# A change to a kernel

A Trainium2 kernel in raw Bass. Each change is traced through the code before it is run; then its result is given, and at the end why.

## The inputs

From the reference program:

~~~python
kernel_name = 'mk_dlrm_tower_d1_rec_r8_82cdd1'
~~~

The reference program's inputs, by name, type and shape:

~~~text
r_dense_x: float32 [2048, 128]
ids: int32 [2048, 26]
tbl_0: float32 [1250, 128]
tbl_1: float32 [1250, 128]
tbl_2: float32 [1250, 128]
tbl_3: float32 [12500, 128]
tbl_4: float32 [1250, 128]
tbl_5: float32 [12500, 128]
tbl_6: float32 [1000, 128]
tbl_7: float32 [125000, 128]
tbl_8: float32 [12500, 128]
tbl_9: float32 [12500, 128]
tbl_10: float32 [12500, 128]
tbl_11: float32 [1000, 128]
tbl_12: float32 [1000, 128]
tbl_13: float32 [1250, 128]
tbl_14: float32 [1000, 128]
tbl_15: float32 [1000, 128]
tbl_16: float32 [12500, 128]
tbl_17: float32 [1000, 128]
tbl_18: float32 [12500, 128]
tbl_19: float32 [12500, 128]
tbl_20: float32 [1250, 128]
tbl_21: float32 [1000, 128]
tbl_22: float32 [1250, 128]
tbl_23: float32 [1250, 128]
tbl_24: float32 [1000, 128]
tbl_25: float32 [1000, 128]
W_top1: float32 [479, 512]
b_top1: float32 [512]
W_top2: float32 [512, 256]
b_top2: float32 [256]
W_top3: float32 [256, 1]
~~~

## The kernel

This version passes the check below. Lines that stand in the diff are not repeated here, as marked.

~~~python
from contextlib import ExitStack
import concourse.bass as bass
import numpy as np
from concourse import mybir
B, D, F = 2048, 128, 27
SIZES = [1250, 1250, 1250, 12500, 1250, 12500, 1000, 125000, 12500, 12500, 12500, 1000, 1000,
         1250, 1000, 1000, 12500, 1000, 12500, 12500, 1250, 1000, 1250, 1250, 1000, 1000]
P = 128
NB, TL, Q, G = 8, 2, 4, 32
C = B // NB
ROWS = 125
NT = 10
RESIDENT = sorted(range(26), key=lambda f: SIZES[f])[:NT]
# ... lines 14 to 20 stand in the diff
STAGES, UNIT = 5, 8 * D
TABLE_UNITS = [(j, c, min(8, CHUNKS[j] - c)) for j in range(NT) for c in range(0, CHUNKS[j], 8)]
UNITS_UPTO = [sum(1 for u in TABLE_UNITS if u[0] <= j) for j in range(NT)]
NU = len(TABLE_UNITS)
W_UNITS = 3
IDB = 5
H1, H2 = 512, 256
PAIRS = F * (F - 1) // 2
# ... lines 29 to 34 stand in the diff
    return flat
def w1_order():
    def row(a, b):
# ... lines 38 to 45 stand in the diff
    with ExitStack() as ctx:
        def sb(name, shape, dt=fp32):
            return ctx.enter_context(nc.sbuf_tensor(name, shape, dt))
        def ps(name, shape, dt=fp32):
            return ctx.enter_context(nc.psum_tensor(name, shape, dt))
        def sem(name):
            return ctx.enter_context(nc.semaphore(name))
        ident = sb("ident", [P, P])
        ones = sb("ones", [P, 1])
        rowid = {n: sb(f"rowid{n}", [P, n]) for n in sorted(set(CHUNKS))}
        ids_all = sb("ids_all", [P, NB, TL, NG], i32)
# ... lines 57 to 63 stand in the diff
        zc = sb("zc", [P, F, TL * G])
# ... lines 65 to 71 stand in the diff
        dense_hi, dense_lo = (sb(n, [P, C], f32r) for n in ("dense_hi", "dense_lo"))
# ... lines 73 to 111 stand in the diff
        unit_loaded = [sem(f"unit_loaded{i}") for i in range(STAGES)]
        weights_loaded = sem("weights_loaded")
        hi_ready = sem("hi_ready")
        lo_ready = sem("lo_ready")
        onehot_ready = sem("onehot_ready")
        onehot_used = sem("onehot_used")
        picked_copied = sem("picked_copied")
        rows_transposed, transposed_copied = sem("rows_transposed"), sem("transposed_copied")
        products_ready, products_copied = sem("products_ready"), sem("products_copied")
        dense_hi_ready, dense_lo_ready = sem("dense_hi_ready"), sem("dense_lo_ready")
        z_hi_ready, z_lo_ready = ([sem(f"{n}{k}") for k in range(ZC)] for n in ("z_hi_ready", "z_lo_ready"))
# ... lines 123 to 129 stand in the diff
        l3_full, y_ready = sem("l3_full"), sem("y_ready")
        y_stored = sem("y_stored")
        PAIR = NT // 2
        TU = (NG + 3) // 4
        TSIZE = [min(4, NG - 4 * u) for u in range(TU)]
        GS = 16
# ... lines 136 to 163 stand in the diff
        @block.sync
        def _(sp):
            def load_dense(b):
                sp.dma_start(dense_x[:, :], dense_t[:, bass.ds(b * C, C)]).then_inc(dense_loaded, 16)
            def load_idb(b, j):
                sp.dma_start(idb[:, j % IDB, :], col_ids[j, bass.ds(b * C, C)].partition_broadcast(P)).then_inc(idb_loaded[j % IDB], 16)
            def stage_free(i):
                if i >= STAGES:
                    sp.wait_ge(hi_ready, i - STAGES + 1)
                    sp.wait_ge(lo_ready, i - STAGES + 1)
            def load_unit(i):
                j, c, n = TABLE_UNITS[i]
                stage_free(i)
                src = tables[RESIDENT[j]].rearrange("(p c) d -> p (c d)", c=CHUNKS[j])
                for rows_ in (slice(0, 112), slice(112, ROWS)):
                    sp.dma_start(stage[rows_, i % STAGES, 0:n * D],
                                 src[rows_, c * D:(c + n) * D]).then_inc(unit_loaded[i % STAGES], 16)
            sp.dma_start(ids_all[:, 0, :, :], row_ids[:, 0]).then_inc(ids0_loaded, 16)
            load_idb(0, 0)
            load_unit(0)
            for j in range(1, IDB):
                load_idb(0, j)
                load_unit(j)
            load_dense(0)
            sp.dma_start(ids_all[:, 1:NB, :, :], row_ids[:, 1:NB]).then_inc(ids_loaded, 16)
# ... lines 189 to 209 stand in the diff
                sp.dma_start(y[bass.ds(b * C, C), :].rearrange("s o -> o s"), ys[:, :]).then_inc(y_stored, 16)
            def exchange(b):
                if early(b, 1):
                    sp.wait_ge(hi_ready, NU + W_UNITS)
                    sp.wait_ge(lo_ready, NU + W_UNITS)
                else:
                    sp.wait_ge(z_lo_ready[ZC - 1], b)
                for t in range(TL) if last_block(b) else [TL - 1]:
                    sp.wait_ge(products_copied, g_use(b, t, GU - 1) + 1)
                    first, n = (t * G, G) if last_block(b) else (0, TL * G)
                    for q in range(Q):
                        c = q * TL * G + first
                        sp.dma_start(scratch.rearrange("(i j) c -> i j c", j=F)[:, :, c:c + n],
                                     zc[32 * q:32 * q + F, :, first:first + n]).then_inc(scratch_written, 16)
                sp.wait_ge(scratch_written, (b + (TL if last_block(b) else 1)) * Q * 16)
                base = scratch[0:1, :].offset
                for k in range(ZC):
                    n = min(ZI, F - 1 - ZI * k)
                    src = bass.AP(scratch.tensor, base + (28 * ZI * k + 1) * C, [[28 * C, n], [C, ZD], [1, C]])
                    sp.dma_start(z[0:n * ZD, k, :], src).then_inc(z_loaded[k], 16)
                src = bass.AP(scratch.tensor, base + 14 * C, [[28 * C, ZD], [1, C]])
# ... lines 231 to 241 stand in the diff
                sp.wait_ge(dense_hi_ready, b)
                sp.wait_ge(dense_lo_ready, b)
                load_dense(b)
            early_idb(1)
            next_dense(1)
            exchange(0)
            with sp.Fori(1, NB - 1) as b:
                late_idb(b)
                early_idb(b + 1)
                next_dense(b + 1)
                exchange(b)
                store_y(b - 1)
            late_idb(NB - 1)
            exchange(NB - 1)
            store_y(NB - 2)
            store_y(NB - 1)
            sp.wait_ge(y_stored, NB * 16)
        @block.gpsimd
        def _(pool):
            def gather(b, t):
                for k, f in enumerate(GATHERED):
                    if k % 4 == 0 and b > 0:
                        pool.wait_ge(rows_transposed, (b - 1) * TL * TU + t * TU + k // 4 + 1)
                    pool.indirect_dma_start(
                        out=rows[:, t, k, :], out_offset=None, in_=tables[f],
                        in_offset=bass.IndirectOffsetOnAxis(ap=ids_all[:, b, t, k:k + 1], axis=0),
                    ).then_inc(gathered[t][k // 4], 16)
            pool.memset(ident[:, :], 0.0).then_inc(memset_done, 1)
            for n in rowid:
                pool.iota(rowid[n][:, :], pattern=[[1, n]], base=0, channel_multiplier=n,
                          allow_small_or_imprecise_dtypes=True).then_inc(consts_ready, 1)
            pool.wait_ge(memset_done, 1)
            pool.affine_select(out=ident[:, :], in_=ident[:, :], compare_op=ALU.not_equal, fill=1.0,
                               base=0, pattern=[[-1, P]], channel_multiplier=1).then_inc(consts_ready, 1)
            pool.wait_ge(ids0_loaded, 16)
            for t in range(TL):
                gather(0, t)
            pool.wait_ge(ids_loaded, 16)
            for b in range(1, NB):
                for t in range(TL):
                    gather(b, t)
        @block.tensor
        def _(pe):
            def pick_rows(b, j):
                if j == 0 and not early(b, 1):
                    pe.wait_ge(picked_copied, b * PAIR)
                if j == 0 and not early(b, 2):
                    pe.wait_ge(y_ready, b - 1)
                if j % 2 == 0 and j >= 4:
                    pe.wait_ge(picked_copied, b * PAIR + j // 2 - 1)
                if early(b, 1):
# ... lines 293 to 304 stand in the diff
                if not early(n, 2):
                    pe.wait_ge(transposed_copied, n - 1)
                for f in range(4 * u, 4 * u + TSIZE[u]):
# ... lines 308 to 376 stand in the diff
                                                start=(i == 0), stop=(i == H2 // P - 1))
                else:
                    pe.wait_ge(terms_ready, b + 1)
                    nc.tensor.matmul(l3_bank[:, 0:C], ones_r[:, :], terms_lo[:, :], start=True, stop=False)
                    last = nc.tensor.matmul(l3_bank[:, 0:C], ones_r[:, :], terms_hi[:, :], start=False, stop=True)
                last.then_inc(l3_full, 1)
            pe.wait_ge(banks_cleared, len(gram))
# ... lines 384 to 422 stand in the diff
                    last = nc.scalar.copy(out, src[:, :, :, t, :, :])
                last.then_inc(picked_copied, 1)
            def copy_transposed(b, t, u):
                act.wait_ge(rows_transposed, (b * TL + t) * TU + u + 1)
                nf = TSIZE[u]
                nc.scalar.copy(feature(t, NT + 4 * u, nf),
                               ring_t[(t * TU + u) % 2][:, 0:nf * P].rearrange("d (f s e) -> d f s e", f=nf, e=2)).then_inc(transposed_copied, 1)
            def table_hi(i):
                j, c, n = TABLE_UNITS[i]
                act.wait_ge(unit_loaded[i % STAGES], 32 * (i // STAGES + 1))
                nc.scalar.copy(tab_hi[0:ROWS, FIRST[j] + c:FIRST[j] + c + n, :].rearrange("p c d -> p (c d)"),
                               stage[0:ROWS, i % STAGES, 0:n * D]).then_inc(hi_ready, 1)
            def weight_hi(part):
                i = NU + part
# ... lines 437 to 459 stand in the diff
                for k in range(ZC):
                    act.wait_ge(z_loaded[k], (b + 1) * ZDMAS[k] * 16)
                    nc.scalar.copy(z_hi[0:ZROWS, k, :], z[0:ZROWS, k, :]).then_inc(z_hi_ready[k], 1)
            def round_dense(b):
                act.wait_ge(dense_loaded, (b + 1) * 16)
# ... lines 465 to 479 stand in the diff
                if not early(b, 1):
                    act.wait_ge(y_stored, b * 16)
                nc.scalar.copy(ys[0:1, :], l3_bank[:, 0:C]).then_inc(y_ready, 1)
            def copy_dense(b):
                act.wait_ge(dense_loaded, (b + 1) * 16)
                if not early(b, 1):
                    act.wait_ge(products_ready, b * TL * GU)
# ... lines 487 to 505 stand in the diff
                    step(0, i - 1)
            round_dense(0)
# ... lines 508 to 549 stand in the diff
                                        ALU.subtract).then_inc(dense_lo_ready, 1)
            def round_z(b, k):
                dve.wait_ge(z_loaded[k], (b + 1) * ZDMAS[k] * 16)
                nc.vector.tensor_copy(z_hi[0:ZROWS, k, :], z[0:ZROWS, k, :]).then_inc(z_hi_ready[k], 1)
            def z_rest(b, k):
# ... lines 555 to 570 stand in the diff
                dve.wait_ge(h2_scaled, b + 1)
                nc.vector.scalar_tensor_tensor(h2[:, 0, :], h2[:, 1, :], w3s[:, 1:2], h2[:, 0, :],
                                               ALU.mult, ALU.add).then_inc(h2_summed, 1)
                dve.wait_ge(h2_summed, b + 1)
                nc.vector.tensor_copy(terms_hi[:, :], h2[:, 0, :]).then_inc(terms_hi_ready, 1)
                dve.wait_ge(terms_hi_ready, b + 1)
                nc.vector.tensor_tensor(terms_lo[:, :], h2[:, 0, :], terms_hi[:, :].bitcast(fp32),
                                        ALU.subtract).then_inc(terms_ready, 1)
            def table_lo(i):
                j, c, n = TABLE_UNITS[i]
                dve.wait_ge(hi_ready, i + 1)
                hi, lo = (x[0:ROWS, FIRST[j] + c:FIRST[j] + c + n, :].rearrange("p c d -> p (c d)") for x in (tab_hi, tab_lo))
                nc.vector.tensor_tensor(lo, stage[0:ROWS, i % STAGES, 0:n * D], hi.bitcast(fp32), ALU.subtract).then_inc(lo_ready, 1)
            def weight_lo(part):
                i = NU + part
# ... lines 586 to 592 stand in the diff
                    w2_parts = (x[:, :, :].rearrange("p k n -> p (k n)") for x in (w2_lo, w2_hi))
                    last = nc.vector.tensor_tensor(next(w2_parts), stage[:, i % STAGES, :], next(w2_parts).bitcast(fp32), ALU.subtract)
                last.then_inc(lo_ready, 1)
            for bank in gram:
                nc.vector.memset(bank[:, :], 0.0).then_inc(banks_cleared, 1)
            nc.vector.memset(ones[:, :], 1.0).then_inc(ones_set, 1)
# ... lines 599 to 604 stand in the diff
                table_lo(i)
                if 1 <= i < NT:
                    compare_table(0, i)
# ... lines 608 to 642 stand in the diff
    nc = _bacc.Bacc("TRN2", target_bir_lowering=False, num_devices=1)
    arrays, args = {}, {}
    def give(name, a):
        a = np.ascontiguousarray(a)
        arrays[f"in_{name}"] = a
        args[name] = nc.dram_tensor(f"in_{name}", a.shape, mybir.dt.from_np(a.dtype), kind="ExternalInput").ap()
        return args[name]
    tables = [give(f"tbl_{f}", inputs[f"tbl_{f}"]) for f in range(26)]
    dense_t = give("r_dense_x", np.asarray(inputs["r_dense_x"]).T)
# ... lines 652 to 661 stand in the diff
~~~

## The check

Each version is built for the chip and then run in the instruction-level simulator with its race detector on. The run must end, and the outputs must be finite and agree with the reference within bounds. A version can fail by a data race, a semaphore race, a deadlock, NaN or inf, wrong values, a read of memory that it has not written, or a refusal by the build. The simulator fills memory that was never written with NaN and refuses most reads of bytes that still belong to an earlier tile. The race detector takes semaphore waits and drains, with what follows from them, as order. Queue order serves between TensorE's matmuls and transposes, except in the row-tile case below; on another engine it does not order a compute instruction's write after an earlier compute instruction's read, whatever the distance. It also counts as data races, when nothing orders them, two engines on one PSUM bank and 32-partition quadrant, reads included; two matmuls from different row tiles of one tiling mode into one bank and quadrant; and two Pool instructions in which different Q7 cores both read or both write the same 16 partitions, the cores being counted from each operand's start partition. A wait on an engine's compute instruction covers its earlier compute instructions. Most reads of SBUF or PSUM bytes last written under another tensor's name are refused, padding included.

## Change 1, to the kernel above

~~~diff
--- before.py
+++ after.py
@@ -14,7 +14,7 @@
 CHUNKS = [SIZES[f] // ROWS for f in RESIDENT]
 FIRST = [sum(CHUNKS[:j]) for j in range(NT + 1)]
 KCH = FIRST[NT]
-SLOTS = 16
+WIDE = 4
 GATHERED = [f for f in range(26) if f not in RESIDENT]
 NG = len(GATHERED)
 ORDER = RESIDENT + GATHERED + [26]
@@ -29,6 +29,7 @@
 ZI, ZD = 9, 13
 ZROWS = ZI * ZD
 ZC = PAIRS // ZROWS
+KROWS = [ZROWS] * (ZC - 1) + [ZROWS + 1, D]
 def pair_rows():
     flat = [28 * i + d for i in range(F - 1) for d in range(1, ZD + 1)]
     flat += [28 * i + 14 for i in range(PAIRS - len(flat))]
@@ -38,8 +39,8 @@
         a, b = min(a, b), max(a, b)
         return a * (F - 1) - a * (a - 1) // 2 + b - a - 1
     rows = [row(ORDER[r // F], ORDER[r % F]) for r in pair_rows()]
-    return np.array(rows + list(range(PAIRS, PAIRS + D)))
-def build(nc, dense_t, row_ids, col_ids, tables, w1, b1, w2, b2, w3, y):
+    return np.array(rows)
+def build(nc, dense_t, row_ids, col_ids, tables, w1, w2, b2, w3, y):
     fp32, f32r, i32 = mybir.dt.float32, mybir.dt.float32r, mybir.dt.int32
     ALU, ACT = mybir.AluOpType, mybir.ActivationFunctionType
     scratch = nc.dram_tensor("scratch", (F * F, C), fp32, kind="Internal").ap()
@@ -57,7 +58,7 @@
         idb = sb("idb", [P, IDB, C], i32)
         tab_hi = sb("tab_hi", [P, KCH, D], f32r)
         tab_lo = sb("tab_lo", [P, KCH, D], f32r)
-        onehot = sb("onehot", [P, SLOTS, C], f32r)
+        onehot = sb("onehot", [P, 18, C], f32r)
         rows = sb("rows", [P, TL, NG, D])
         dense_x = sb("dense_x", [P, C])
         et = sb("et", [P, TL, P // 2, F, 2])
@@ -65,7 +66,6 @@
         shared = nc.sbuf_base
         z = sb("z", [P, ZC, C])
         z_hi, z_lo = (sb(n, [P, ZC, C], f32r) for n in ("z_hi", "z_lo"))
-        h1 = sb("h1", [P, 2, C])
         h1_hi, h1_lo = (sb(n, [P, H1 // P, C], f32r) for n in ("h1_hi", "h1_lo"))
         h2 = sb("h2", [P, H2 // P, C])
         stage = nc.alloc_sbuf_tensor_at("stage", [P, STAGES, UNIT], fp32, offset=shared)
@@ -73,39 +73,40 @@
         w1_hi, w1_lo = (sb(n, [P, ZC + 1, H1], f32r) for n in ("w1_hi", "w1_lo"))
         w2_hi, w2_lo = (sb(n, [P, H1 // P, H2], f32r) for n in ("w2_hi", "w2_lo"))
         w3s = sb("w3s", [P, H2 // P])
-        b1s = sb("b1s", [P, H1 // P])
         b2s = sb("b2s", [P, H2 // P])
         terms_hi, terms_lo = (sb(n, [P, C], f32r) for n in ("terms_hi", "terms_lo"))
         ones_r = sb("ones_r", [P, 1], f32r)
         ys = sb("ys", [1, C])
         ring_t = [ps(f"ring_t{i}", [P, 512]) for i in range(2)]
         ring_m = [ps(f"ring_m{i}", [P, 512]) for i in range(2)]
-        gram = [ps(f"gram{i}", [P, 512]) for i in range(4)]
+        gram = [ps(f"gram{i}", [P, 512]) for i in range(2)]
+        mlp = ps("mlp", [P, 512])
+        numbers = ps("numbers", [P, sum(rowid), WIDE])
         l3_bank = ring_m[0][0:1, :]
-        def g_bank(k):
-            return gram[k]
         def last_block(b):
             return isinstance(b, int) and b == NB - 1
         L1_UNITS, L2_UNITS = H1 // P, H2 // P
-        def h1_parts(b):
-            return [[o] for o in range(L1_UNITS)] if at_end(b) else [[0, 1], [2, 3]]
-        def at_end(b):
-            return isinstance(b, int) and b >= NB - 2
         def l1_out(b, o):
-            if at_end(b):
-                banks = [g_bank(2), g_bank(3), *ring_t] if last_block(b) else [*ring_t, *ring_m]
-                return banks[o][:, 0:C]
-            return g_bank(2 + o // 2)[:, (o % 2) * C:(o % 2 + 1) * C]
+            banks = [*gram, *ring_t] if last_block(b) else [*gram, *gram]
+            return banks[o][:, 0:C]
         def l2_out(b, o):
-            if at_end(b):
-                banks = [ring_m[1], g_bank(0)] if last_block(b) else [g_bank(0), g_bank(1)]
-                return banks[o][:, 0:C]
-            return ring_m[1][:, o * C:(o + 1) * C]
+            if last_block(b):
+                return [ring_m[1], mlp][o][:, 0:C]
+            return mlp[:, o * C:(o + 1) * C]
+        def unit_slots(i):
+            j, c, n = TABLE_UNITS[i]
+            first = 16 if c else 8 * (j % 2)
+            return onehot[0:ROWS, first:first + n, :]
+        def unit_used_before(b, i):
+            if i >= 2 and i < NT:
+                return b * NU + i - 1
+            return (b - 1) * NU + (i if i >= NT else NT - 2 + i) + 1
         def feature(t, slot, n=1):
             return et[:, t, :, slot:slot + n, :].rearrange("d s f e -> d f s e")
         memset_done = sem("memset_done")
         consts_ready = sem("consts_ready")
         banks_cleared, ones_rounded = sem("banks_cleared"), sem("ones_rounded")
+        numbers_ready, bias_row_ready = sem("numbers_ready"), sem("bias_row_ready")
         ids0_loaded, ids_loaded = sem("ids0_loaded"), sem("ids_loaded")
         idb_loaded = [sem(f"idb_loaded{i}") for i in range(IDB)]
         dense_loaded, dense_copied = sem("dense_loaded"), sem("dense_copied")
@@ -123,7 +124,7 @@
         h1_hi_ready, h1_lo_ready = sem("h1_hi_ready"), sem("h1_lo_ready")
         scratch_written = sem("scratch_written")
         z_loaded = [sem(f"z_loaded{k}") for k in range(ZC)]
-        l1_full, h1_ready = sem("l1_full"), sem("h1_ready")
+        l1_full = sem("l1_full")
         ones_set, h2_summed, terms_hi_ready = sem("ones_set"), sem("h2_summed"), sem("terms_hi_ready")
         h2_scaled, terms_ready = sem("h2_scaled"), sem("terms_ready")
         l2_full, h2_ready = sem("l2_full"), sem("h2_ready")
@@ -136,28 +137,17 @@
         GU = G // GS
         ZDMAS = [1, 1, 2]
         STEPS = NT
-        L1_STEP = 7
+        L1_STEP, Z_STEP = 6, 5
+        TURNS = {1: (0, 0), 2: (0, 1), 3: (0, 2), 4: (0, 3), 5: (1, 0), 6: (1, 1), 7: (1, 2), 8: (1, 3)}
         gathered = [[sem(f"gathered{t}_{u}") for u in range(TU)] for t in range(TL)]
         def transposed(b, t):
             return (b * TL + t + 1) * TU
-        def picked_before_mlp_ends(b):
-            return NB * PAIR if isinstance(b, int) else (b + 2) * PAIR
         def g_use(b, t, u):
             return b * (TL * GU) + t * GU + u
         def early(n, depth):
             return isinstance(n, int) and n < depth
-        def mlp_inside(b):
-            return not (early(b, 1) or last_block(b))
-        def onehot_free(b, k):
-            if k >= SLOTS:
-                return b * KCH + k - SLOTS + 1
-            return (b - 1) * KCH + range(k, KCH, SLOTS)[-1] + 1
-        def turns0(j):
-            return {3: [0], 5: [1], 7: [2], 9: [3]}.get(j, [])
-        def turns1(t, u):
-            return {(0, 1): [0, 1], (1, 0): [2, 3]}.get((t, u), [])
         def products_in(t, u):
-            return g_bank(2 * t + u)[:, 0:GS * F].rearrange("p (s j) -> p j s", j=F)
+            return gram[u][:, 0:GS * F].rearrange("p (s j) -> p j s", j=F)
         def products_out(t, u):
             return zc[:, :, t * G + GS * u:t * G + GS * (u + 1)]
         block = ctx.enter_context(nc.Block())
@@ -189,21 +179,22 @@
             for i in range(IDB, NU):
                 load_unit(i)
                 if i < NT:
-                    sp.wait_ge(onehot_ready, FIRST[i - IDB + 1])
+                    sp.wait_ge(onehot_ready, UNITS_UPTO[i - IDB])
                     load_idb(0, i)
+            row = 0
             for i in (NU, NU + 1):
                 stage_free(i)
                 for k in (2 * (i - NU), 2 * (i - NU) + 1):
-                    n = ZROWS if k < ZC else D
+                    n = KROWS[k]
                     sp.dma_start(stage[0:n, i % STAGES, (k % 2) * H1:(k % 2 + 1) * H1],
-                                 w1[k * ZROWS:k * ZROWS + n]).then_inc(unit_loaded[i % STAGES], 16)
+                                 w1[row:row + n]).then_inc(unit_loaded[i % STAGES], 16)
+                    row += n
             i = NU + 2
             stage_free(i)
             for k in range(2):
                 sp.dma_start(stage[:, i % STAGES, k * 2 * H2:(k + 1) * 2 * H2].rearrange("p (k n) -> p k n", n=H2),
                              w2.rearrange("(k p) n -> p k n", p=P)[:, 2 * k:2 * k + 2, :]).then_inc(unit_loaded[i % STAGES], 16)
             sp.dma_start(w3s[:, :], w3).then_inc(weights_loaded, 16)
-            sp.dma_start(b1s[:, :], b1).then_inc(weights_loaded, 16)
             sp.dma_start(b2s[:, :], b2).then_inc(weights_loaded, 16)
             def store_y(b):
                 sp.wait_ge(y_ready, b + 1)
@@ -231,11 +222,11 @@
                 sp.dma_start(z[ZROWS - ZD:ZROWS, ZC - 1, :], src).then_inc(z_loaded[ZC - 1], 16)
             def early_idb(b):
                 for j in range(IDB):
-                    sp.wait_ge(onehot_ready, (b - 1) * KCH + FIRST[NT - IDB + j + 1])
+                    sp.wait_ge(onehot_ready, (b - 1) * NU + UNITS_UPTO[NT - IDB + j])
                     load_idb(b, j)
             def late_idb(b):
                 for j in range(IDB, NT):
-                    sp.wait_ge(onehot_ready, b * KCH + FIRST[j - IDB + 1])
+                    sp.wait_ge(onehot_ready, b * NU + UNITS_UPTO[j - IDB])
                     load_idb(b, j)
             def next_dense(b):
                 sp.wait_ge(dense_copied, b)
@@ -293,12 +284,16 @@
                     pe.wait_ge(hi_ready, UNITS_UPTO[j])
                     pe.wait_ge(lo_ready, UNITS_UPTO[j])
                 out = ring_m[(j // 2) % 2][:, (j % 2) * C:(j % 2 + 1) * C]
-                for k in range(FIRST[j], FIRST[j + 1]):
-                    pe.wait_ge(onehot_ready, b * KCH + k + 1)
-                    chosen = onehot[0:ROWS, k % SLOTS, :]
-                    nc.tensor.matmul(out, tab_hi[0:ROWS, k, :], chosen, start=(k == FIRST[j]), stop=False)
-                    nc.tensor.matmul(out, tab_lo[0:ROWS, k, :], chosen,
-                                     start=False, stop=(k == FIRST[j + 1] - 1)).then_inc(onehot_used, 1)
+                for i, (unit, c, n) in enumerate(TABLE_UNITS):
+                    if unit != j:
+                        continue
+                    pe.wait_ge(onehot_ready, b * NU + i + 1)
+                    chosen = unit_slots(i)
+                    for k in range(c, c + n):
+                        nc.tensor.matmul(out, tab_hi[0:ROWS, FIRST[j] + k, :], chosen[:, k - c, :], start=(k == 0), stop=False)
+                        last = nc.tensor.matmul(out, tab_lo[0:ROWS, FIRST[j] + k, :], chosen[:, k - c, :],
+                                                start=False, stop=(k == CHUNKS[j] - 1))
+                    last.then_inc(onehot_used, 1)
             def transpose_rows(b, t, u):
                 pe.wait_ge(gathered[t][u], (b + 1) * TSIZE[u] * 16)
                 n = (b * TL + t) * TU + u
@@ -308,69 +303,59 @@
                     last = nc.tensor.transpose(ring_t[(t * TU + u) % 2][:, (f % 4) * P:(f % 4 + 1) * P],
                                                rows[:, t, f, :], ident[:, :])
                 last.then_inc(rows_transposed, 1)
-            def products(b, t):
-                if t == 0:
-                    pe.wait_ge(transposed_copied, transposed(b, 0))
+            def products(b, t, u):
+                pe.wait_ge(transposed_copied, transposed(b, t))
+                if (t, u) == (0, 0):
                     pe.wait_ge(picked_copied, (b + 1) * PAIR)
                     pe.wait_ge(dense_copied, b + 1)
-                for u in range(GU):
-                    for v in turns1(t, u):
-                        transpose_rows(b, 1, v)
-                    if t == 1 and u == 0:
-                        pe.wait_ge(transposed_copied, transposed(b, 1))
-                    if not early(b, 1):
-                        pe.wait_ge(products_copied, g_use(b - 1, t, u) + 1)
-                    if mlp_inside(b):
-                        if (t, u) == (0, 1):
-                            layer2(b - 1)
-                        if (t, u) == (1, 0):
-                            pe.wait_ge(h1_ready, b * L1_UNITS)
-                            layer3(b - 1)
-                    for k in range(GS):
-                        for q in range(Q):
-                            s = q * G + GS * u + k
-                            one = et[:, t, s // 2, :, s % 2]
-                            last = nc.tensor.matmul(g_bank(2 * t + u)[32 * q:32 * q + F, k * F:(k + 1) * F],
-                                                    one, one[:, 0:F], start=True, stop=True)
-                    last.then_inc(products_ready, 1)
+                if t == 1:
+                    pe.wait_ge(products_copied, g_use(b, 0, u) + 1)
+                elif not early(b, 1):
+                    pe.wait_ge(products_copied, g_use(b - 1, 1, u) + 1)
+                    pe.wait_ge(h1_lo_ready, (b - 1) * L1_UNITS + 3 + u)
+                for k in range(GS):
+                    for q in range(Q):
+                        s = q * G + GS * u + k
+                        one = et[:, t, s // 2, :, s % 2]
+                        last = nc.tensor.matmul(gram[u][32 * q:32 * q + F, k * F:(k + 1) * F],
+                                                one, one[:, 0:F], start=True, stop=True)
+                last.then_inc(products_ready, 1)
             def times(out, w_hi, w_lo, x_hi, x_lo, start, stop):
                 nc.tensor.matmul(out, w_hi, x_lo, start=start, stop=False)
                 nc.tensor.matmul(out, w_lo, x_hi, start=False, stop=False)
                 return nc.tensor.matmul(out, w_hi, x_hi, start=False, stop=stop)
             def wait_for_layer1(b):
                 pe.wait_ge(lo_ready, NU + W_UNITS)
+                pe.wait_ge(bias_row_ready, 2)
                 pe.wait_ge(dense_lo_ready, b + 1)
-                if isinstance(b, int) and b == NB - 2:
-                    pe.wait_ge(transposed_copied, transposed(NB - 1, TL - 1))
-                else:
-                    pe.wait_ge(products_copied, (b + 1) * TL * GU)
+                pe.wait_ge(products_copied, (b + 1) * TL * GU)
             def layer1(b, o, i):
                 k = (i - 1) % (ZC + 1)
-                n, cols = ZROWS if k < ZC else D, slice(o * P, (o + 1) * P)
+                n, cols = KROWS[k], slice(o * P, (o + 1) * P)
                 if o == 0 and k < ZC:
                     pe.wait_ge(z_lo_ready[k], b + 1)
+                if o >= 2 and i == 0 and not last_block(b):
+                    pe.wait_ge(h1_lo_ready, b * L1_UNITS + o - 1)
                 x_hi, x_lo = (z_hi[0:n, k, :], z_lo[0:n, k, :]) if k < ZC else (dense_hi[:, :], dense_lo[:, :])
                 last = times(l1_out(b, o), w1_hi[0:n, k, cols], w1_lo[0:n, k, cols], x_hi, x_lo, i == 0, i == ZC)
                 if i == ZC:
                     last.then_inc(l1_full, 1)
             def layer2(b):
-                pe.wait_ge(picked_copied, picked_before_mlp_ends(b))
-                if at_end(b):
-                    pe.wait_ge(products_copied, NB * TL * GU)
                 terms = [(o, i) for o in range(H2 // P) for i in range(H1 // P)]
-                if at_end(b):
+                if last_block(b):
                     terms.sort(key=lambda term: term[1])
-                ends = {part[0]: part[-1] for part in h1_parts(b)}
+                elif not early(b, 1):
+                    pe.wait_ge(h2_ready, b * L2_UNITS)
                 for o, i in terms:
-                    if o == 0 and i in ends:
-                        pe.wait_ge(h1_lo_ready, b * L1_UNITS + ends[i] + 1)
+                    if o == 0:
+                        pe.wait_ge(h1_lo_ready, b * L1_UNITS + i + 1)
                     cols = slice(o * P, (o + 1) * P)
                     last = times(l2_out(b, o), w2_hi[:, i, cols], w2_lo[:, i, cols],
                                  h1_hi[:, i, :], h1_lo[:, i, :], i == 0, i == H1 // P - 1)
                     if i == H1 // P - 1:
                         last.then_inc(l2_full, 1)
             def layer3(b):
-                if isinstance(b, int):
+                if last_block(b):
                     for i in range(H2 // P):
                         pe.wait_ge(h2_ready, b * L2_UNITS + i + 1)
                         last = nc.tensor.matmul(l3_bank[:, 0:C], w3s[:, i:i + 1], h2[:, i, :],
@@ -384,39 +369,39 @@
             pe.wait_ge(ones_rounded, 1)
             pe.wait_ge(consts_ready, 1 + len(rowid))
             def one_block(b):
+                behind = not early(b, 1)
                 for j in range(STEPS):
-                    for u in turns0(j):
-                        transpose_rows(b, 0, u)
+                    if j in TURNS:
+                        transpose_rows(b, *TURNS[j])
                     pick_rows(b, j)
-                    if j in (L1_STEP, L1_STEP + 1) and mlp_inside(b):
+                    if behind and j >= L1_STEP:
                         if j == L1_STEP:
                             wait_for_layer1(b - 1)
-                        for o in (2 * (j - L1_STEP), 2 * (j - L1_STEP) + 1):
-                            for i in range(ZC + 1):
-                                layer1(b - 1, o, i)
-                for t in range(TL):
-                    products(b, t)
+                        for i in range(ZC + 1):
+                            layer1(b - 1, j - L1_STEP, i)
+                products(b, 0, 0)
+                if behind:
+                    layer2(b - 1)
+                products(b, 0, 1)
+                products(b, 1, 0)
+                if behind:
+                    layer3(b - 1)
+                products(b, 1, 1)
             one_block(0)
-            pe.wait_ge(weights_loaded, 3 * 16)
+            pe.wait_ge(weights_loaded, 2 * 16)
             with pe.Fori(1, NB - 1) as b:
                 one_block(b)
             one_block(NB - 1)
-            wait_for_layer1(NB - 2)
-            for o in range(H1 // P):
-                for i in range(ZC + 1):
-                    layer1(NB - 2, o, i)
-            layer2(NB - 2)
             wait_for_layer1(NB - 1)
             for i in range(ZC + 1):
                 for o in range(H1 // P):
                     layer1(NB - 1, o, i)
-            layer3(NB - 2)
             layer2(NB - 1)
             layer3(NB - 1)
         @block.scalar
         def _(act):
             def copy_picked(b, jj):
-                act.wait_ge(onehot_used, b * KCH + FIRST[2 * jj + 2])
+                act.wait_ge(onehot_used, b * NU + UNITS_UPTO[2 * jj + 1])
                 src = ring_m[jj % 2][:, :].rearrange("d (h q t g e) -> d h q t g e", h=2, q=Q, t=TL, e=2)
                 for t in range(TL):
                     out = et[:, t, :, 2 * jj:2 * jj + 2, :].rearrange("d (q g) f e -> d f q g e", q=Q)
@@ -437,23 +422,16 @@
                 act.wait_ge(unit_loaded[i % STAGES], 32 * (i // STAGES + 1))
                 if part < 2:
                     for c in (2 * part, 2 * part + 1):
-                        n = ZROWS if c < ZC else D
+                        n = KROWS[c]
                         last = nc.scalar.copy(w1_hi[0:n, c, :], stage[0:n, i % STAGES, (c % 2) * H1:(c % 2 + 1) * H1])
                 else:
                     last = nc.scalar.copy(w2_hi[:, :, :].rearrange("p k n -> p (k n)"), stage[:, i % STAGES, :])
                 last.then_inc(hi_ready, 1)
-            def copy_products(b, t):
-                if t == 0 and not early(b, 1):
+            def copy_products(b, t, u):
+                if (t, u) == (0, 0) and not early(b, 1):
                     act.wait_ge(scratch_written, b * Q * 16)
-                for u in range(GU):
-                    for v in turns1(t, u):
-                        copy_transposed(b, 1, v)
-                    if (t, u) == (0, 1) and mlp_inside(b):
-                        relu2(b - 1)
-                    if (t, u) == (1, 0) and mlp_inside(b):
-                        copy_y(b - 1)
-                    act.wait_ge(products_ready, g_use(b, t, u) + 1)
-                    nc.scalar.copy(products_out(t, u), products_in(t, u)).then_inc(products_copied, 1)
+                act.wait_ge(products_ready, g_use(b, t, u) + 1)
+                nc.scalar.copy(products_out(t, u), products_in(t, u)).then_inc(products_copied, 1)
             def round_z(b):
                 if not early(b, 1):
                     act.wait_ge(l1_full, b * L1_UNITS)
@@ -465,15 +443,14 @@
                 if not early(b, 1):
                     act.wait_ge(l1_full, b * L1_UNITS)
                 nc.scalar.copy(dense_hi[:, :], dense_x[:, :]).then_inc(dense_hi_ready, 1)
-            def relu1(b, part):
-                act.wait_ge(l1_full, b * L1_UNITS + part[-1] + 1)
-                if not (part[0] == 0 and early(b, 1)):
-                    act.wait_ge(h1_lo_ready, b * L1_UNITS + part[-1] + 1 - 2)
-                for o in part:
-                    nc.scalar.activation(h1[:, o % 2, :], l1_out(b, o), ACT.Relu, bias=b1s[:, o:o + 1]).then_inc(h1_ready, 1)
+            def relu1(b, o):
+                act.wait_ge(l1_full, b * L1_UNITS + o + 1)
+                if o == 0 and not early(b, 1):
+                    act.wait_ge(l2_full, b * L2_UNITS)
+                nc.scalar.activation(h1_hi[:, o, :], l1_out(b, o), ACT.Relu).then_inc(h1_hi_ready, 1)
             def relu2(b):
                 for o in range(L2_UNITS):
-                    act.wait_ge(l2_full, b * L2_UNITS + (o + 1 if at_end(b) else L2_UNITS))
+                    act.wait_ge(l2_full, b * L2_UNITS + (o + 1 if last_block(b) else L2_UNITS))
                     nc.scalar.activation(h2[:, o, :], l2_out(b, o), ACT.Relu, bias=b2s[:, o:o + 1]).then_inc(h2_ready, 1)
             def copy_y(b):
                 act.wait_ge(l3_full, b + 1)
@@ -487,19 +464,30 @@
                 nc.scalar.copy(et[:, :, :, F - 1, :].rearrange("d t (q g) e -> d q t g e", q=Q),
                                dense_x[:, :].rearrange("d (q t g e) -> d q t g e", q=Q, t=TL, e=2)).then_inc(dense_copied, 1)
             def step(b, j):
+                behind = not early(b, 1)
+                if j > L1_STEP and behind:
+                    relu1(b - 1, j - L1_STEP - 1)
                 if j == 2:
                     copy_dense(b)
-                for u in turns0(j):
-                    copy_transposed(b, 0, u)
-                if j == L1_STEP - 1 and not early(b, 1):
+                if j in TURNS:
+                    copy_transposed(b, *TURNS[j])
+                if j == Z_STEP and behind:
                     round_z(b - 1)
-                if j == L1_STEP + 1 and mlp_inside(b):
-                    relu1(b - 1, [0, 1])
-                if j == L1_STEP + 2 and mlp_inside(b):
-                    relu1(b - 1, [2, 3])
-                    round_dense(b)
                 if j % 2 == 1:
                     copy_picked(b, j // 2)
+            def finish(b):
+                behind = not early(b, 1)
+                if behind:
+                    relu1(b - 1, L1_UNITS - 1)
+                    round_dense(b)
+                copy_products(b, 0, 0)
+                if behind:
+                    relu2(b - 1)
+                copy_products(b, 0, 1)
+                copy_products(b, 1, 0)
+                if behind:
+                    copy_y(b - 1)
+                copy_products(b, 1, 1)
             for i in range(NU):
                 table_hi(i)
                 if 1 <= i <= NT - 1:
@@ -508,42 +496,37 @@
             step(0, NT - 1)
             for part in range(W_UNITS):
                 weight_hi(part)
-            for t in range(TL):
-                copy_products(0, t)
-            act.wait_ge(weights_loaded, 3 * 16)
-            def rest_of_block(b):
+            finish(0)
+            act.wait_ge(weights_loaded, 2 * 16)
+            with act.Fori(1, NB - 1) as b:
                 for j in range(STEPS):
                     step(b, j)
-                for t in range(TL):
-                    copy_products(b, t)
-            with act.Fori(1, NB - 1) as b:
-                rest_of_block(b)
-            rest_of_block(NB - 1)
-            for b in (NB - 2, NB - 1):
-                for part in h1_parts(b):
-                    relu1(b, part)
-                if b == NB - 1:
-                    copy_y(NB - 2)
-                relu2(b)
+                finish(b)
+            for j in range(STEPS):
+                step(NB - 1, j)
+            finish(NB - 1)
+            for o in range(L1_UNITS):
+                relu1(NB - 1, o)
+            relu2(NB - 1)
             copy_y(NB - 1)
         @block.vector
         def _(dve):
-            def compare(b, k):
-                j = next(j for j in range(NT) if k < FIRST[j + 1])
-                if k == FIRST[j]:
+            def compare(b, i):
+                j, c, n = TABLE_UNITS[i]
+                if c == 0:
                     dve.wait_ge(idb_loaded[j % IDB], (b * (NT // IDB) + j // IDB + 1) * 16)
-                if k >= SLOTS or not early(b, 1):
-                    dve.wait_ge(onehot_used, onehot_free(b, k))
-                c = k - FIRST[j]
-                nc.vector.tensor_scalar(onehot[0:ROWS, k % SLOTS, :], idb[0:ROWS, j % IDB, :],
-                                        rowid[CHUNKS[j]][0:ROWS, c:c + 1], None, ALU.is_equal).then_inc(onehot_ready, 1)
+                if 2 <= i < NT or not early(b, 1):
+                    dve.wait_ge(onehot_used, unit_used_before(b, i))
+                first = sum(m for m in rowid if m < CHUNKS[j]) + c
+                shape = [ROWS, n, C // WIDE, WIDE]
+                ids = idb[0:ROWS, j % IDB, :].rearrange("p (o s r) -> p o s r", o=1, r=WIDE).broadcast_to(shape)
+                row = numbers[0:ROWS, first:first + n, :].unsqueeze(2).broadcast_to(shape)
+                nc.vector.tensor_tensor(unit_slots(i).rearrange("p n (s r) -> p n s r", r=WIDE), ids, row,
+                                        ALU.is_equal).then_inc(onehot_ready, 1)
             def compare_table(b, j):
-                for k in range(FIRST[j], FIRST[j + 1]):
-                    compare(b, k)
-            def round_dense(b):
-                dve.wait_ge(dense_loaded, (b + 1) * 16)
-                dve.wait_ge(l1_full, b * L1_UNITS)
-                nc.vector.tensor_copy(dense_hi[:, :], dense_x[:, :]).then_inc(dense_hi_ready, 1)
+                for i in range(NU):
+                    if TABLE_UNITS[i][0] == j:
+                        compare(b, i)
             def dense_rest(b):
                 dve.wait_ge(dense_hi_ready, b + 1)
                 nc.vector.tensor_tensor(dense_lo[:, :], dense_x[:, :], dense_hi[:, :].bitcast(fp32),
@@ -555,16 +538,10 @@
                 dve.wait_ge(z_hi_ready[k], b + 1)
                 nc.vector.tensor_tensor(z_lo[0:ZROWS, k, :], z[0:ZROWS, k, :], z_hi[0:ZROWS, k, :].bitcast(fp32),
                                         ALU.subtract).then_inc(z_lo_ready[k], 1)
-            def split_h1(b, part):
-                dve.wait_ge(h1_ready, b * L1_UNITS + part[-1] + 1)
-                if part[0] == 0 and not early(b, 1):
-                    dve.wait_ge(l2_full, b * L2_UNITS)
-                first, n = part[0], len(part)
-                src = h1[:, first % 2:first % 2 + n, :].rearrange("p k c -> p (k c)")
-                hi, lo = (x[:, first:first + n, :].rearrange("p k c -> p (k c)") for x in (h1_hi, h1_lo))
-                nc.vector.tensor_copy(hi, src).then_inc(h1_hi_ready, n)
-                dve.wait_ge(h1_hi_ready, b * L1_UNITS + part[-1] + 1)
-                nc.vector.tensor_tensor(lo, src, hi.bitcast(fp32), ALU.subtract).then_inc(h1_lo_ready, n)
+            def h1_rest(b, o):
+                dve.wait_ge(h1_hi_ready, b * L1_UNITS + o + 1)
+                nc.vector.scalar_tensor_tensor(h1_lo[:, o, :], l1_out(b, o), 0.0, h1_hi[:, o, :].bitcast(fp32),
+                                               ALU.max, ALU.subtract).then_inc(h1_lo_ready, 1)
             def layer3_terms(b):
                 dve.wait_ge(h2_ready, (b + 1) * L2_UNITS)
                 nc.vector.tensor_scalar(h2[:, 0, :], h2[:, 0, :], w3s[:, 0:1], None, ALU.mult).then_inc(h2_scaled, 1)
@@ -586,7 +563,7 @@
                 dve.wait_ge(hi_ready, i + 1)
                 if part < 2:
                     for c in (2 * part, 2 * part + 1):
-                        n = ZROWS if c < ZC else D
+                        n = KROWS[c]
                         last = nc.vector.tensor_tensor(w1_lo[0:n, c, :], stage[0:n, i % STAGES, (c % 2) * H1:(c % 2 + 1) * H1],
                                                        w1_hi[0:n, c, :].bitcast(fp32), ALU.subtract)
                 else:
@@ -599,6 +576,11 @@
             dve.wait_ge(ones_set, 1)
             nc.vector.tensor_copy(ones_r[:, :], ones[:, :]).then_inc(ones_rounded, 1)
             dve.wait_ge(consts_ready, 1 + len(rowid))
+            for n in rowid:
+                first = sum(m for m in rowid if m < n)
+                nc.vector.tensor_copy(numbers[:, first:first + n, :],
+                                      rowid[n][:, :].unsqueeze(2).broadcast_to([P, n, WIDE])).then_inc(numbers_ready, 1)
+            dve.wait_ge(numbers_ready, len(rowid))
             for i in range(NU):
                 if i == 0:
                     compare_table(0, 0)
@@ -608,35 +590,35 @@
             dense_rest(0)
             for part in range(W_UNITS):
                 weight_lo(part)
-            for k in range(SLOTS):
-                compare(1, k)
+            nc.vector.memset(z_hi[:, ZC - 1, :], 1.0).then_inc(bias_row_ready, 1)
+            nc.vector.memset(z_lo[:, ZC - 1, :], 0.0).then_inc(bias_row_ready, 1)
+            compare_table(1, 0)
+            compare_table(1, 1)
             def rest_of_block(b, ahead):
                 for j in range(2, NT):
                     compare_table(b, j)
-                    if j == L1_STEP + 1:
+                    if j == L1_STEP:
                         for k in range(ZC):
                             z_rest(b - 1, k)
-                if mlp_inside(b):
-                    split_h1(b - 1, [0, 1])
-                    split_h1(b - 1, [2, 3])
-                    dense_rest(b)
-                for k in range(SLOTS) if ahead else []:
-                    compare(b + 1, k)
-                    if k == SLOTS // 2:
-                        layer3_terms(b - 1)
-            dve.wait_ge(weights_loaded, 3 * 16)
+                    if j >= L1_STEP + 2:
+                        h1_rest(b - 1, j - L1_STEP - 2)
+                if ahead:
+                    compare_table(b + 1, 0)
+                h1_rest(b - 1, 2)
+                if ahead:
+                    compare_table(b + 1, 1)
+                h1_rest(b - 1, 3)
+                dense_rest(b)
+                layer3_terms(b - 1)
+            dve.wait_ge(weights_loaded, 2 * 16)
             with dve.Fori(1, NB - 1) as b:
                 rest_of_block(b, True)
             rest_of_block(NB - 1, False)
-            for b in (NB - 2, NB - 1):
-                if b == NB - 1:
-                    round_dense(b)
-                    dense_rest(b)
-                    for k in range(ZC):
-                        round_z(b, k)
-                        z_rest(b, k)
-                for part in h1_parts(b):
-                    split_h1(b, part)
+            for k in range(ZC):
+                round_z(NB - 1, k)
+                z_rest(NB - 1, k)
+            for o in range(L1_UNITS):
+                h1_rest(NB - 1, o)
 def kernel(**inputs):
     import concourse.bacc as _bacc
     from concourse.bass_utils import run_bass_kernel_spmd as _run
@@ -652,10 +634,11 @@
     ids = np.asarray(inputs["ids"])
     row_ids = give("row_ids", ids[:, GATHERED].reshape(NB, Q, TL, G, NG).transpose(1, 3, 0, 2, 4).reshape(P, NB, TL, NG))
     col_ids = give("col_ids", ids[:, RESIDENT].T)
-    w1 = give("W_top1", np.asarray(inputs["W_top1"])[w1_order()])
+    w1, b1 = np.asarray(inputs["W_top1"]), np.asarray(inputs["b_top1"])
+    w1 = give("W_top1", np.concatenate([w1[w1_order()], b1.reshape(1, -1), w1[PAIRS:]]))
     w2 = give("W_top2", inputs["W_top2"])
-    b1, b2, w3 = (give(n, np.asarray(inputs[n]).reshape(-1, P).T) for n in ("b_top1", "b_top2", "W_top3"))
+    b2, w3 = (give(n, np.asarray(inputs[n]).reshape(-1, P).T) for n in ("b_top2", "W_top3"))
     y = nc.dram_tensor("out_y", (B, 1), mybir.dt.float32, kind="ExternalOutput").ap()
-    build(nc, dense_t, row_ids, col_ids, tables, w1, b1, w2, b2, w3, y)
+    build(nc, dense_t, row_ids, col_ids, tables, w1, w2, b2, w3, y)
     r = _run(nc, [arrays], core_ids=[0])
     return r.results[0]["out_y"]
~~~

### Trace

1. The diff, hunk by hunk.
 - `SLOTS` goes; `WIDE = 4`, `KROWS = [117, 117, 118, 128]` come. w1 gains a bias row after the 351 pair rows.
 - `onehot` has 18 slots, addressed by `unit_slots`; `h1`, `b1s` and `h1_ready` go.
 - PSUM: `gram` shrinks to 2 banks; `mlp` and `numbers` are new.
 - `onehot_ready` and `onehot_used` count units per block (NU) instead of chunks.
 - PE: transposes at `TURNS`, layer 1 in steps 6 to 9, products by (t, u), layers 2 and 3 among them.
 - ACT: `relu1` writes `h1_hi` from PSUM; `finish` is new.
 - DVE: `compare` is a tensor_tensor with a PSUM operand; `h1_rest` reads PSUM; two memsets touch `z_hi` and `z_lo`.

2. Units. The ten smallest tables are the eight of size 1000 (features 6, 11, 12, 14, 15, 17, 21, 24, 25). Counting SIZES gives indices 6, 11, 12, 14, 15, 17, 21, 24, 25: nine of 1000, then one of 1250. So CHUNKS is nine 8s and a 10, KCH = 82, NU = 11, with units 0 to 9 at c = 0 and unit 10 = (9, 8, 2). `UNITS_UPTO` = 1..9, 11. Unit 9 uses slots 8 to 15 and unit 10 slots 16 and 17: 18 slots fit.

3. Slot reuse. Unit i in 2..9 waits b*11 + i - 1, so unit i-2 of this block is used. Unit 0 of block b waits (b-1)*11 + 9, which covers unit 8; unit 1 waits (b-1)*11 + 10, unit 9; unit 10 waits b*11, unit 10 of the previous block. All three match their previous users. In block 0, unit 10 has no wait and no previous user.

4. PSUM capacity. ring_t 2, ring_m 2, gram 2, mlp 1, and numbers. `sum(rowid)` over keys {8, 10} is 18; 18*4*4 = 288 bytes, one bank. The total is 8 banks, which fits.

5. `numbers`: two DVE copies, 8*4 then 10*4 elements, `numbers_ready` 2, then a wait. In `compare`, first = 0 for 8 and 8 for 10, plus c. At unit 10, `numbers[8+8 : 18]` is in range. Only DVE touches this bank. The tensor_tensor has one SBUF input and one PSUM input, which the Trainium skill's PSUM page allows. Shapes are [125, n, 64, 4] on both; id j%5 comes from SBUF int32, and int-to-fp32 values below 1250 compare exactly. Is the row number right? iota gives p*n + c, the same as before. The comparison output is f32r in SBUF. Four dimensions with partition are allowed, and a broadcast step is 0; the `o` dimension of size 1 broadcasts to n.

6. idb reuse. `early_idb(b)` at j waits (b-1)*11 + UNITS_UPTO[5+j], namely the unit of table 5+j; `late_idb` waits table j-5. For j = 4 it waits 11, both units of table 9. The initial loop at i = 5..9 waits `UNITS_UPTO[i-5]`. At i = 10, a table unit is loaded without an idb. Could this cycle at startup? i = 9 waits for compare 4, which needs PE's use of 2 and that needs `hi_ready` and `lo_ready` for 3; stages for 3 are already loaded. DVE does `table_lo(i)` then compare of table i, whose wait is use of unit i-2; PE pick i-2 needs lo i-1. That advances.

7. Block 0 start on PE: step j = 4 waits `picked_copied` 1; ACT runs steps interleaved with `table_hi`. ACT at `table_hi(i)` runs presumably `step(0, i-1)`. TURNS 1..8 place transposes there; PE's transpose n waits `transposed_copied` n-1, and ACT copies in the same order. At step 3 PE transposes before pick 3, then ACT copies the transpose before `copy_picked(1)`. Orders agree. `copy_dense` in ACT step 2 for block b waits `products_ready` b*4 and dense loaded. TU = 4, since NG = 16. Rows in step 1..8 cover all eight turns.

8. et overwrite: transposes of block b write et in ACT step 1, after products b-1 have read it. Which wait covers this? ACT's `copy_products(b-1,1,1)` in `finish` waited `products_ready` for the last use, earlier on ACT, and covers PE's reads.

9. gram with the next layer 1. PE step 6 of block b: `wait_for_layer1(b-1)` waits `products_copied` b*4, so gram is drained. l1 outputs o = 0..3 go to gram0, gram1, gram0, gram1. For o = 2 the wait is `h1_lo_ready` (b-1)*4 + 1, so DVE has read o = 0; `h1_rest` itself waits `h1_hi_ready`, so ACT has finished too. Products(b,0,u) wait (b-1)*4 + 3 + u, so o = 2 and o = 3 are read. This closes against both readers.

10. A stale strip: is unused gram content (partitions 27..31 of quadrants) read by `products_in`? `copy_products` reads all 128 partitions. The memset supplies zeros at first; layer 1 then writes columns 0 to 255 on 128 partitions. The bytes are written under the same tensor name, finite, and `exchange` stores only 27 of each 32. Products use start=True on each quadrant; no group stays open, and layer 1's group has been read.

11. ACT and DVE on one gram bank. `relu1(o)` reads gram[o%2]; `h1_rest(o)` reads it only after `h1_hi_ready` o+1. `relu1(o+2)` waits l1_full of o+2, which PE started after `h1_lo_ready` o+1. Ordered. In the last block l1 banks are gram0, gram1, ring_t0, ring_t1, each separate. The ring_t banks: last transposes were copied, covered by `wait_for_layer1`'s products, since products waited `transposed_copied`.

12. Deadlock through the steps of middle block b. PE step 6: pick 6, then l1 o0. Step 7 o1; step 8 needs h1_lo o0 first. DVE order is compares 2..6, z_rest, compare 7, compare 8 then h1_rest 0, compare 9 then h1_rest 1. Compare 8 needs use of unit 6: PE pick 6 is done before l1. PE's step 8 pick needs compare 8, issued. l1 o2 needs h1_rest 0, needing ACT `relu1(0)` in ACT step 7, which follows step 6 only. PE pick 8 first waits `picked_copied` for jj = 2 +1: 8//2-1 = 3, so jj 2, ACT step 5. Good. Step 9: compare 9 waits use of unit 7, and unit 10 the prior block's. Then h1_rest 1 needs ACT relu1(1), at step 8. PE l1 o3 waits h1_lo 2. DVE next compare(b+1,0) waits use of unit 8, PE step 8 pick, done; then h1_rest 2, compare unit 1 waits unit 9 used, PE pick 9, preceding l1 o3. h1_rest 3 then needs relu1(3) in `finish`. ACT step 9 runs relu1(2), then `copy_picked(4)`. No cycle appears.

13. Z timing: ACT `round_z(b-1)` at step 5 needs z loaded, which needs all products of b-1 copied; done at finish. It waits `l1_full` for z_hi reuse. DVE z_rest follows compare 6, which waits use of unit 4; PE is not in layer 1 yet. SP's `exchange(b-1)` reload of z waits `z_lo_ready` b-1. SP order at block b is `late_idb(b)`, `early_idb(b+1)`, `next_dense`, `exchange(b)`. Could `early_idb` need something later? It waits units 5..10 of block b, with no dependence on z of b; z of b-1 is already in flight. `next_dense` waits dense_hi and dense_lo ready b. ACT `round_dense(b)` in `finish(b)` and DVE `dense_rest(b)` come at the same block. For b+1: dense b rounded, then loads b+1.

14. z_hi row 117 is the bias. The memsets cover all partitions of chunk 2 with 1.0 and 0.0. Are they before the first z writes? DVE's memset comes after `weight_lo`, before compare(1,·), while ACT's `round_z(0)` writes z_hi rows 0..116 of the same chunk in ACT step(1,5). Its waits are `z_loaded[2]` ≥ 32, plus DVE progress through `onehot_used`: `copy_picked` in ACT step 1 of block 1 waits `onehot_used` for unit 1, whose PE matmul waited `onehot_ready` for unit 1 of block 1, issued by DVE after the memset. A wait on an engine's compute instruction covers its earlier compute instructions, so it is ordered. DVE's own z_lo write follows in z_rest: the WAW against the memset on the same engine has PE/ACT's chain behind it through `z_hi_ready`.

15. Shared storage: `stage` is allocated at `shared`, overlapping z, z_hi, z_lo, h1_hi. Stage is 5*1024*4 = 20480 bytes: z takes 3*256*4 = 3072, z_hi to 6144, z_lo to 9216, h1_hi to 13312, h1_lo to 17408, h2 to 19456. The region ends 1024 bytes short of stage, where the old layout with h1 (2048) reached 21504. What follows h2 depends on the line between the hunks, left out except that line 72 stands between `stage` and w1_hi; next allocated are dense_hi and dense_lo, 1024 bytes each. If they sit at 19456, stage bytes 19456..20479 alias dense_hi.

16. Follow that. Line 72 shown is `dense_hi, dense_lo = ...` directly after `stage`; no pad is printed. `alloc_sbuf_tensor_at` may or may not advance the base; no line shows it. If it does not, dense_hi at [19456, 20480) equals stage slot 4, elements 768..1023. ACT order: table_hi for all 11 units, possibly with `round_dense(0)` after, then `weight_hi`. Slot 4 is used by units 4, 9 only; i = 14 does not exist, as weight units are 11, 12, 13 in slots 1, 2, 3. `round_dense(0)` writes slot 4 there, and DVE's table_lo(9) read needs `lo_ready` ordering. ACT's `step(0, NT - 1)` waits `onehot_used` 11, which needs lo_ready 11, before or after `round_dense(0)`: the printed context has `round_dense(0)` before `step(0, NT - 1)`. At that point ACT has done step(0,8) at most, whose jj = 3 copy waits only UNITS_UPTO[7] = 8 and lo 8.

17. Is table_lo(9) covered otherwise? `copy_transposed(0,1,3)` at step 8 waits PE's transpose, after pick 7. PE pick 7 waits lo 8. Nothing printed gives lo 10 before `round_dense(0)`, which also lacks an l1 wait at b = 0. DVE's read of stage slot 4 for unit 9, n*D = 1024 elements, therefore overlaps dense_hi's write under the alias. Reads under another tensor's name could also meet this. It rests on the allocator's base handling.

18. The same aliasing for z memset: stage slot 1 spans bytes 4096..8191 and z_hi[2] is at 5120..6143, z_lo[2] at 8192..9215 in slot 2. Stage 1 and 2 carry weight units 11 and 12. DVE memsets after its own `weight_lo` of them; ACT's reads came before `hi_ready`, awaited. DVE's own WAR: the `weight_lo` reads of stage in units 11 and 12 (slots 1 and 2), then a DVE memset of those bytes with no wait on `lo_ready` between. The check states that on an engine other than TensorE queue order does not order a write after an earlier read, whatever the distance. The weight_lo(0) instructions read stage[0:n, 1, 0:512] and [512:1024], bytes 4096..8191; memset z_hi[2] writes 5120..6143. Neither the printed loop `for part in range(W_UNITS): weight_lo(part)` nor the memset waits on lo. `weight_lo`'s waits are on `hi_ready`, ACT's work, which does not cover DVE's reads. This is unordered on every schedule.

19. Forecast. Deadlock, banks, counts and slots close. Step 18 is a certain unordered write-after-read at the memset of z_hi over the stage slot just read by `weight_lo`; step 17 is a conditional second. A data race is expected first.

Verdict before the run: it fails with a data race (chance of passing: 12 in 100).

### Result

The version was refused by the build.

~~~text
AssertionError: memset: ap has dtype dt.float32r, which MEMSET cannot write (the compiler back end fails NEFF generation with NCC_IXCG864, an ISA check); memset a float32 bitcast of the access pattern instead, ap.bitcast(dt.float32), which fills it with the constant's float32 bits (a float32r matmul truncates the low 12 mantissa bits of whatever the tile holds)
  line 642, in kernel: build(nc, dense_t, row_ids, col_ids, tables, w1, w2, b2, w3, y)
  line 512, in build: @block.vector
  line 593, in _: nc.vector.memset(z_hi[:, ZC - 1, :], 1.0).then_inc(bias_row_ready, 1)
~~~

## Trying a fix

The message refuses line 593, `nc.vector.memset(z_hi[:, ZC - 1, :], 1.0)`: `z_hi` is float32r, a dtype MEMSET cannot write. The change added that line to make the bias row, and the `z_lo` memset below repeats the slip. Both need `.bitcast(fp32)`; the bits of 1.0 and 0.0 survive truncation. The refusal hid step 18: the same memsets overwrite stage slots 1 and 2 behind `weight_lo`, so DVE must first wait for 14 `lo_ready` counts. Step 17 also likely holds: the region shrank from 21504 to 19456 bytes, under the 20480 of `stage`, so `dense_hi` likely lies on slot 4. ACT's `round_dense(0)` then has to follow `table_lo(9)`; a wait for `NU` counts supplies this without more SBUF.

~~~diff
--- before.py
+++ after.py
@@ -493,4 +493,5 @@
                 if 1 <= i <= NT - 1:
                     step(0, i - 1)
+            act.wait_ge(lo_ready, NU)
             round_dense(0)
             step(0, NT - 1)
@@ -591,6 +592,7 @@
             for part in range(W_UNITS):
                 weight_lo(part)
-            nc.vector.memset(z_hi[:, ZC - 1, :], 1.0).then_inc(bias_row_ready, 1)
-            nc.vector.memset(z_lo[:, ZC - 1, :], 0.0).then_inc(bias_row_ready, 1)
+            dve.wait_ge(lo_ready, NU + W_UNITS)
+            nc.vector.memset(z_hi[:, ZC - 1, :].bitcast(fp32), 1.0).then_inc(bias_row_ready, 1)
+            nc.vector.memset(z_lo[:, ZC - 1, :].bitcast(fp32), 0.0).then_inc(bias_row_ready, 1)
             compare_table(1, 0)
             compare_table(1, 1)
~~~

The bitcasts give MEMSET a legal dtype, and the DVE wait orders both fills after every stage read. The ACT wait cannot close a cycle: `table_lo(10)` needs eleven `hi_ready` counts and the use of unit 7, both supplied by ACT work already issued. No storage is added. The remaining risk is a fault behind the refusal, such as the mixed-dtype comparison in the simulator or a storage overlap resting on left-out lines. Passing is more likely than not. Chance of passing: 72 in 100.

The patched version passed the check.

The run confirms that the build accepts both fills and that the bitcasts and the two waits pass together; nothing was run on a chip. It proves neither wait alone: the DVE wait follows from printed lines, while the ACT wait rests on unprinted allocator behaviour. The bitcasts cure the refusal. The ACT wait for 11 asks one count beyond `table_lo(9)`. The 14 counts that DVE "must first wait for" are also one too many: the fills overlap stage slots 1 and 2, last read by `weight_lo(0)` and `weight_lo(1)`, so 13 would do. "Both supplied by ACT work" is false: PE increments `onehot_used`.

## Why change 1 failed

The deciding rule is the message's own: MEMSET takes no float32r destination, and the builder asserts while the block is being built, before any instruction runs. Before the change the float32r constant `ones_r` came from a memset of the fp32 tensor `ones` followed by a `tensor_copy`, so no printed memset had a float32r operand.

On a chip. The build refuses this version, so no program exists and nothing reaches a chip.

The trace in hindsight. Step 14 went wrong by omission: it took up "The memsets cover all partitions of chunk 2 with 1.0 and 0.0" and checked only order, assuming the destination legal. Step 18 looked at the same instructions for order alone, and step 19 put a run-time race first without testing whether the build accepts the operand. The `f32r` in the declaration, beside `nc.vector.memset(ones[:, :], 1.0)` and `nc.vector.tensor_copy(ones_r[:, :], ones[:, :])`, was printed and would have raised the question.

Step 18's overlap recounts correctly: `z_hi` chunk 2 at bytes 5120 to 6143 lies in stage slot 1, read by `weight_lo(0)`. It is likely a real second fault, but no run showed it; the patched version orders it with the `lo_ready` wait on DVE. The overlap of steps 15 to 17 is likely too and was not shown either; the patched version keeps the layout and orders the write of `dense_hi` by the wait on ACT.

Step 2 says "eight of size 1000", but its own list and SIZES give nine. Step 15 calls the line between the hunks left out, but line 72 is printed in the kernel and declares `dense_hi` and `dense_lo`, as step 16 says; only the allocator's handling of the base is not printed. Step 16 places the copy of jj = 3 in `step(0,8)`, but `copy_picked` runs only at odd j, so it belongs to `step(0,7)`; the bound of 8 is unchanged.

To carry over. When a change adds a memset, look up the declared dtype of its destination before tracing order: a float32r access pattern is refused by the build; a float32 bitcast of it can be filled instead.
